# A change to a kernel

A Trainium2 kernel in raw Bass. Each change is traced through the code before it is run; then its result is given, and at the end why.

## The inputs

The reference program's inputs, by name, type and shape:

~~~text
x: float32 [32, 128, 1024]
ctx_4096: float32 [32, 128, 1024]
L0_xattn_Wq: float32 [128, 128]
L0_xattn_bq: float32 [128]
L0_xattn_Wk: float32 [128, 128]
L0_xattn_bk: float32 [128]
L0_xattn_Wv: float32 [128, 128]
L0_xattn_bv: float32 [128]
L0_xattn_Wo: float32 [128, 128]
L0_xattn_bo: float32 [128]
L0_xattn_gn_w: float32 [128]
L0_xattn_gn_b: float32 [128]
L1_xattn_Wq: float32 [1024, 1024]
L1_xattn_Aq: float32 [1024, 16]
L1_xattn_Bq: float32 [16, 1024]
L1_xattn_Wk: float32 [1024, 256]
L1_xattn_Ak: float32 [1024, 16]
L1_xattn_Bk: float32 [16, 256]
L1_xattn_Wv: float32 [1024, 256]
L1_xattn_Av: float32 [1024, 16]
L1_xattn_Bv: float32 [16, 256]
L1_xattn_Wo: float32 [1024, 1024]
L1_xattn_Ao: float32 [1024, 16]
L1_xattn_Bo: float32 [16, 1024]
~~~

## The kernel

This version passes the check below. Parts that the changes do not touch are left out, as marked.

~~~python
from contextlib import ExitStack
import concourse.bass as bass
from concourse import mybir
F32 = mybir.dt.float32
F32R = mybir.dt.float32r
BF16 = mybir.dt.bfloat16
ALU = mybir.AluOpType
ACT = mybir.ActivationFunctionType
AX_X = mybir.AxisListType.X
P = 128
BANK = 512
DMA = 16
def xattn_two_layers(nc, x, ctx_4096, ctx_turned, first_layer, wkv_in, w_units, factors_kv, factors_q, factors_o, out):
    B, E, L = x.shape
# ... lines 15 to 23 left out
    NQ = NKV // GQ
# ... lines 25 to 27 left out
    GB = 4
# ... lines 29 to 32 left out
    SCORE0 = float(E) ** -0.5
# ... lines 34 to 37 left out
    with ExitStack() as ctx:
# ... lines 39 to 41 left out
        def sb(name, shape, dt=F32):
            size = 4
            for n in shape[1:]:
                size *= n
            a = at[0]
            at[0] = a + (size + 31) // 32 * 32
            assert at[0] <= end, (name, at[0], end)
            return nc.alloc_sbuf_tensor_at(name, shape, dt, offset=a)
# ... lines 50 to 66 left out
        x_in[0] = sb("x_in0", [P, L])
        y_in[1] = sb("y_in1", [P, L])
        x_in[1] = sb("x_in1", [P, L])
        yT[1] = sb("yT1", [P, NC, 2, P], F32R)
        x_hi = sb("x_hi", [P, L], F32R)
        x_lo = sb("x_lo", [P, L], F32R)
        h_out = [sb(f"h_out{i}", [P, L]) for i in range(2)]
# ... lines 74 to 78 left out
        COLS = {"kv": 2 * KV, "q": HID, "o": HID}
        lora, lora_raw = {}, {}
        def factor_tiles(table, name, dt, *which):
# ... lines 82 to 102 stand in the diff
        bn = sb("bn", [P, 2, 6])
        st, st2, both_st, mv, dev, ve, rstd = (
            norm[:, 0:1], norm[:, 1:2], norm[:, 0:2], norm[:, 2:4], norm[:, 4:5], norm[:, 5:6], norm[:, 6:7])
        xbias, nm, gsc, gbi = ([norm[:, 8 + 2 * k + i:9 + 2 * k + i] for i in range(2)] for k in range(4))
# ... lines 107 to 114 left out
        SCORE_ROWS, STACK_ROWS, LSE_ROWS = slice(0, 3 * HD), slice(0, 3 * HD + 2), slice(3 * HD, 3 * HD + 2)
        BOTH_ROWS, THIRD_ROWS = slice(0, 2 * HD), slice(2 * HD, 3 * HD)
# ... lines 117 to 166 left out
        def f32(ap):
            return ap.bitcast(F32)
        wqT0, wkT0, woT0 = (w0T[:, i * P:(i + 1) * P] for i in range(3))
# ... lines 170 to 181 stand in the diff
            *(f"score_in{i}" for i in range(4)),
            "score_keys0", "score_keys1", *(f"again_in{i}" for i in range(4)), "rows_in0", "rows_in1", "v_in0", "v_in1", "sc_mm", "max", "neg", "exp",
# ... lines 184 to 187 left out
        CONST = {n: i + 1 for i, n in enumerate((
            "ident_zero", "mask_zero", "ident", "above", "mask", "half", "avg", "stats"))}
# ... lines 190 to 194 left out
        def unit_of(b):
            return FIRST_Q + b - 1
# ... lines 197 to 200 left out
        LATE_STATS = B - 3
# ... lines 202 to 215 left out
        def raw_out(n):
            return DMA * len(range(FIRST_O + (n - FIRST_O) % RAW, n + 1, RAW))
# ... lines 218 to 229 stand in the diff
        for n in range(NC):
            small["prep", n] = bank((4, 5, 0, 1)[n % 4])
            if n >= 4:
                small_freed["prep", n] = ("prep_merged", n - 3)
        for b in range(B - 1):
            small["kT", b] = bank(3)[:, 2 * P:4 * P]
            if b:
                small_freed["kT", b] = ("kT", b)
# ... lines 238 to 242 left out
        PRODUCT_SLOTS = {i: (m, part) for m, both in enumerate(((0, 1), (2, 3), (4, 5), (7, 8), (9, 10), (11, 12), (13, 15)))
                         for part, i in enumerate(both)}
# ... lines 245 to 248 left out
        LOG_GROUPS = ((0, 1, 2, 3), (4, 5), (6,), (7,))
# ... lines 250 to 368 left out
        def log_columns(chunk):
            first = LOG_GROUPS[chunk][0] % GB * GB * NQ
            return slice(first, first + GB * NQ * len(LOG_GROUPS[chunk]))
# ... lines 372 to 376 left out
            return bank(turn_bank(i)).rearrange("p (c n) -> p c n", c=GROUP)
        def op_part(m, part):
# ... lines 379 to 384 stand in the diff
                    name, count = small_freed[key]
                    pe.wait_ge(S[name], count)
                return small[key]
            def wait_yT(b, half):
                pe.wait_ge(S["yT_lo"], 2 * b + half + 1)
            def prep_product(n):
                m, c, half = units[n]
                ps = small_bank("prep", n)
# ... lines 393 to 397 left out
                pe.matmul(ps, lora[m][FACTOR_ROWS, c * P:(c + 1) * P],
                          lora[m][FACTOR_ROWS, HID + half * BANK:HID + (half + 1) * BANK],
                          start=True, stop=True).then_inc(S["prep_mm"], 1)
            def gram_products(b):
                if b:
                    pe.wait_ge(S["gram_m"], b)
                    pe.wait_ge(S["gram_h"], b)
# ... lines 405 to 409 left out
                m.then_inc(S["gram_mm"], 1)
            def kv_products(b, chunks):
                final = NC - 1
                for c in chunks:
                    if c == 0 and b:
                        pe.wait_ge(S["kv"], b)
                    if b == 0:
                        wait_yT(0, c // 4)
                        pe.wait_ge(S["wkv_lo_dve" if c in LOWER else "wkv_lo_pool"],
                                   (LOWER if c in LOWER else POOL_LOWER).index(c) + 1)
                    for part, w in ((0, wkv_hi), (0, wkv_lo), (1, wkv_hi)):
                        first = c == 0 and part == 0 and w is wkv_hi
                        m = pe.matmul(bank(2), yT[b % 2][:, c, part, :], w[:, c, :], start=first,
                                      stop=c == final and part == 1)
                    if c == final:
                        m.then_inc(S["kv_mm"], 1)
            def turn_gram(b):
                ps = small_bank("gram", b)
# ... lines 428 to 442 stand in the diff
                pe.wait_ge(S["gram"], b + 1)
                pe.matmul(ps[:, 0:P], gram[:], wkT0, start=True, stop=True).then_inc(S["t1_mm"], 1)
# ... lines 445 to 453 stand in the diff
                pe.matmul(ps[:, 0:P], att[:], woT0, start=True, stop=True).then_inc(S["n1_mm"], 1)
            def mix_product(b):
                ps = small_bank("mix", b)
                pe.wait_ge(S["n1"], b + 1)
                pe.matmul(ps[:, 0:P], wv0[:], n1[:], start=True, stop=True)
                pe.matmul(ps[:, P:P + 1], n1[:], bv_col, start=True, stop=True).then_inc(S["mix_mm"], 1)
            def turn_k(b):
                ps = small_bank("kT", b)
                pe.wait_ge(S["kv_keys"], b + 1)
                for c in range(KV // P):
                    m = pe.transpose(ps[:, c * P:(c + 1) * P], kv_sb[b % 2][:, c * P:(c + 1) * P], ident[:])
                m.then_inc(S["kT_mm"], 1)
            def mixed_x(b):
                if b == 0:
                    pe.wait_ge(S["prep_merged"], NC)
# ... lines 469 to 472 left out
                pe.wait_ge(S["mix_hi"], b + 1)
                for part, xs in ((0, x_hi), (0, x_lo), (1, x_hi)):
                    if part:
                        pe.wait_ge(S["mix_lo"], b + 1)
                    elif xs is x_hi:
                        pe.wait_ge(S["x_hi"], b + 1)
                    else:
                        pe.wait_ge(S["x_lo"], b + 1)
# ... lines 481 to 484 left out
                m.then_inc(S["mx_mm"], 1)
            def turn_h(i):
# ... lines 487 to 489 left out
                elif turn_bank(i) == 3:
                    pe.wait_ge(S["gram_m"], B)
                    pe.wait_ge(S["gram_h"], B)
                    pe.wait_ge(S["kT"], B - 1)
# ... lines 494 to 560 left out
            def scores(n):
                k, g = divmod(n, GQ)
                place = score_place[n]
                if n == 0:
                    pe.wait_ge(S["h"], B)
                    pe.wait_ge(S["kT"], B)
                    pe.wait_ge(S["ve"], B)
# ... lines 568 to 577 left out
            def turn_log(chunk):
# ... lines 579 to 587 left out
                for i in range(len(LOG_GROUPS[chunk])):
                    first = columns.start + i * GB * NQ
# ... lines 590 to 620 left out
            pe.wait_ge(S["const"], CONST["ident"])
# ... lines 622 to 628 left out
            prep_product(6)
            t1_product(0)
            kv_products(0, (0,))
# ... lines 632 to 637 stand in the diff
            kv_products(0, (7,))
            mix_product(0)
            for b in range(1, B):
                last = b == B - 1
                gram_products(b)
                kv_products(b, (0,))
                turn_gram(b)
                kv_products(b, (1,))
                t1_product(b)
# ... lines 647 to 652 stand in the diff
                    turn_h(0)
                kv_products(b, (4,))
                n1_product(b)
                kv_products(b, (5,))
# ... lines 657 to 665 stand in the diff
                    var_product(b - 1)
                kv_products(b, (7,))
                if last:
                    turn_h(3)
            mixed_x(B - 1)
            turn_k(B - 1)
            for w in range(END):
# ... lines 673 to 678 left out
                elif w < QUERY_SLOTS:
# ... lines 680 to 699 left out
        def scalar_program(act):
# ... lines 701 to 708 left out
            def round_yT(b, half=None):
                if b >= B:
                    return
                if b >= 2:
                    act.wait_ge(S["kv_mm"], b - 1)
                    act.wait_ge(S["gram_mm"], b - 1)
                act.wait_ge(S[f"yT_in{b % 2}"], DMA * (b // 2 + 1))
                of = yT_chunks(half)
                act.copy(yT[b % 2][:, of, 0, :], yT_in[b % 2][:, of, :]).then_inc(S["yT_hi"], 1)
            def prep_round(n):
# ... lines 719 to 724 left out
                act.wait_ge(S["prep_merged"], n + 1)
# ... lines 726 to 735 left out
            def begin_gram(b):
                if b:
                    act.wait_ge(S["gram_turn"], b)
                    act.wait_ge(S["gram_h"], b)
                act.wait_ge(S["gram_mm"], b + 1)
                act.copy(gram_mixed[:], bank(3)[:, P:2 * P]).then_inc(S["gram_m"], 1)
            def split_x(b):
                act.wait_ge(S[f"x_in{b % 2}"], DMA * (b // 2 + 1))
                if b:
                    act.wait_ge(S["mx_mm"], b)
                act.copy(x_hi[:], x_in[b % 2][:]).then_inc(S["x_hi"], 1)
            def sum_y(b):
                if b >= B:
                    return
                if b >= 2:
                    act.wait_ge(S["t1"], b - 1)
# ... lines 752 to 764 stand in the diff
            def softmax0(b):
                act.wait_ge(S["s_neg"], b + 1)
                act.activation(att[:], att[:], ACT.Exp, bias=att_stat[:, 1:2], scale=1.0,
# ... lines 768 to 774 stand in the diff
                if b >= 2:
                    act.wait_ge(S[f"h_out{b % 2}"], DMA * (b // 2))
                act.wait_ge(S["gbi"], b + 1)
                act.activation(h_out[b % 2][:], mixed_banks(b)[:], ACT.Identity, bias=gbi[b % 2],
                               scale=gsc[b % 2]).then_inc(S["h"], 1)
# ... lines 780 to 786 left out
            def evacuate_kT(b):
# ... lines 788 to 790 left out
                act.copy(kT_sb[b % 2][:, :, 0, :], small["kT", b][:, 0:KV].rearrange("p (q t) -> p q t", q=NQ)).then_inc(S["kT_hi"], 1)
# ... lines 792 to 811 left out
            def probabilities(n):
# ... lines 813 to 819 left out
                act.activation(probT[:, n % PROBS, :], again_bank(n), ACT.Exp, scale=SCORE1).then_inc(S["st_exp"], 1)
# ... lines 821 to 833 left out
            prep_round(0)
            begin_gram(0)
# ... lines 836 to 842 stand in the diff
            softmax0(0)
            round_yT(1, 0)
# ... lines 845 to 849 left out
            for b in range(1, B):
                last = b == B - 1
# ... lines 852 to 859 stand in the diff
                    write_h(b - 3)
                evacuate_kT(b - 1)
# ... lines 862 to 867 stand in the diff
                evacuate_n1(b)
                split_x(b)
                if b > 1 and unit_of(b - 1) < FIRST_O:
                    prep_round(unit_of(b - 1))
# ... lines 872 to 897 left out
        def vector_program(dve):
            def lower_part(m, rows, of):
                return dve.tensor_tensor(lora[m][rows, of], lora_raw[m][rows, of], f32(lora[m][rows, of]), ALU.subtract)
            def lower_a(m):
                dve.wait_ge(S["lora_a_hi"], 3)
                lower_part(m, A_LOWER, slice(0, HID)).then_inc(S["lora_a_lo"], 1)
            def lower_b(m):
                dve.wait_ge(S["lora_b_hi"], MODULES[m])
                lower_part(m, B_LOWER, slice(HID, HID + COLS[m])).then_inc(S["lora_b_lo"], 1)
            def rest_yT(b, half):
                if b >= B:
                    return
                dve.wait_ge(S["yT_hi"], 2 * b + half + 1 if b < 2 else b + 3)
                of = yT_chunks(half)
                dve.tensor_tensor(yT[b % 2][:, of, 1, :], yT_in[b % 2][:, of, :], f32(yT[b % 2][:, of, 0, :]),
                                  ALU.subtract).then_inc(S["yT_lo"], 1)
            def prep_merge(n):
                raw = raw_piece(n)
                if n < FIRST_Q:
                    if n % 2 == 0:
                        dve.wait_ge(S[f"wkv_in{n // 2}"], DMA)
                else:
                    dve.wait_ge(S[f"w_raw{raw_of(n)}"], raw_in(n))
                dve.wait_ge(S["prep_mm"], n + 1)
                dve.scalar_tensor_tensor(raw, small["prep", n], LORA_SCALE, raw, ALU.mult, ALU.add).then_inc(S["prep_merged"], 1)
            def begin_gram(b):
                if b:
                    dve.wait_ge(S["t1_mm"], b)
                dve.wait_ge(S["gram_m"], b + 1)
                dve.tensor_tensor(gram[:], bank(3)[:, 0:P], gram_mixed[:], ALU.add).then_inc(S["gram_h"], 1)
            def finish_gram(b):
                dve.wait_ge(S["gram_h"], b + 1)
                dve.wait_ge(S["gram_turn"], b + 1)
                dve.tensor_tensor(gram[:], small["gram", b][:, 0:P], gram[:], ALU.add).then_inc(S["gram"], 1)
# ... lines 932 to 938 stand in the diff
                dve.wait_ge(S["mx_mm"], b + 1)
                for half in range(2):
                    dve.bn_stats(bn[:, half, :], mixed_banks(b)[:, half * BANK:(half + 1) * BANK]).then_inc(S["bn"], 1)
                dve.wait_ge(S["bn"], 2 * (b + 1))
# ... lines 943 to 959 stand in the diff
                dve.tensor_scalar(ve, var, EPS, None, ALU.add).then_inc(S["ve"], 1)
            def norm_scale(b):
                if b >= 2:
                    dve.wait_ge(S["h"], b - 1)
                dve.wait_ge(S["pow"], b + 1)
                dve.tensor_scalar(gsc[b % 2], rstd, gnw_col, None, ALU.mult).then_inc(S["gsc"], 1)
# ... lines 966 to 978 stand in the diff
                dve.wait_ge(S["s_max"], b + 1)
                dve.tensor_scalar(att_stat[:, 1:2], att_stat[:, 0:1], -1.0, None, ALU.mult).then_inc(S["s_neg"], 1)
            def softmax0_end(b):
# ... lines 982 to 984 left out
                dve.tensor_scalar(att[:], att[:], att_stat[:, 3:4], None, ALU.mult).then_inc(S["att"], 1)
            def add_mix(b):
                ps = small["mix", b]
                dve.wait_ge(S["mix_mm"], b + 1)
                dve.tensor_tensor(mix[:], ps[:, 0:P], ident[:], ALU.add).then_inc(S["mix"], 1)
                dve.tensor_tensor(xbias[b % 2], ps[:, P:P + 1], bo_col, ALU.add).then_inc(S["xbias"], 1)
            def rest_mix(b):
                dve.wait_ge(S["mix_hi"], b + 1)
                dve.tensor_tensor(mix_split[:, 1, :], mix[:], f32(mix_split[:, 0, :]), ALU.subtract).then_inc(S["mix_lo"], 1)
            def split_hT(i):
                hi, lo = hT_tile(i)
                if i >= 8:
# ... lines 997 to 1002 left out
                    dve.tensor_scalar(hi, turned(i), 1.0, None, ALU.mult).then_inc(S["hT_hi"], 1)
                dve.wait_ge(S["hT_hi"], i + 1)
                dve.tensor_tensor(lo, turned(i), f32(hi), ALU.subtract).then_inc(S["hT_lo"], 1)
            def rest_kT(b):
                dve.wait_ge(S["kT_hi"], b + 1)
                dve.tensor_tensor(kT_sb[b % 2][:, :, 1, :], small["kT", b][:, 0:KV].rearrange("p (q t) -> p q t", q=NQ),
                                  f32(kT_sb[b % 2][:, :, 0, :]), ALU.subtract).then_inc(S["kT"], 1)
            def split_q(u):
# ... lines 1011 to 1013 left out
                if u == 0:
                    dve.wait_ge(S["mx_mm"], B)
# ... lines 1016 to 1021 left out
                dve.tensor_scalar(hi, made, 1.0, None, ALU.mult).then_inc(S["q_hi"], 1)
                dve.wait_ge(S["q_hi"], u + 1)
                dve.tensor_tensor(lo, made, f32(hi), ALU.subtract).then_inc(S["q_lo"], 1)
            def maxima(n):
# ... lines 1026 to 1037 left out
                dve.tensor_scalar(negs[:, n % RING, :], largest, -SCORE1, None, ALU.mult).then_inc(S["neg"], 1)
            def log_sums(chunk):
# ... lines 1040 to 1042 left out
                dve.scalar_tensor_tensor(top, part, 1.0 / SCORE1, top, ALU.mult, ALU.add).then_inc(S["lse"], 1)
# ... lines 1044 to 1056 left out
            def out_lo(m, half):
# ... lines 1058 to 1061 left out
                dve.tensor_tensor(wo[m][1][:, of, :], wo_raw[m][:, of, :], f32(wo[m][0][:, of, :]),
                                  ALU.subtract).then_inc(S["wo_lo"], 1)
            def split_op(pair, m):
# ... lines 1065 to 1078 left out
                dve.tensor_scalar(op_part(m, 0), tile, 1.0, None, ALU.mult).then_inc(S["op_hi"], 1)
                dve.wait_ge(S["op_hi"], PRODUCTS * pair + m + 1)
                dve.tensor_tensor(op_part(m, 1), tile, f32(op_part(m, 0)), ALU.subtract).then_inc(S["op_lo"], 1)
            def combine(pair, which):
                a11, a12, a21, a22 = (c_sb[:, i, :] for i in range(4))
                if which == 1:
                    dve.wait_ge(S["c"], 4 * pair + 4)
                    dve.wait_ge(S["op_lo"], PRODUCTS * pair + 1)
                    dve.tensor_tensor(a11, a11, a21, ALU.subtract).then_inc(S["comb"], 1)
                elif which == 2:
# ... lines 1089 to 1091 left out
                    dve.tensor_tensor(s2_sb[:], a22, a11, ALU.subtract).then_inc(S["comb"], 1)
                elif which == 3:
                    dve.wait_ge(S["comb"], 4 * pair + 2)
                    dve.tensor_tensor(a21, a21, a22, ALU.add).then_inc(S["comb"], 1)
                else:
                    dve.wait_ge(S["op_lo"], PRODUCTS * pair + 2)
                    dve.wait_ge(S["comb"], 4 * pair + 3)
                    dve.tensor_tensor(a12, a12, s2_sb[:], ALU.subtract).then_inc(S["comb"], 1)
            def add_out(pair, which):
# ... lines 1101 to 1108 left out
                if (pair, which) == LAST_PRODUCT:
                    for half, columns in enumerate(halves):
# ... lines 1111 to 1113 left out
                        dve.tensor_tensor(h_blk[block][:, columns], out_bank(pair, which - half)[:, columns],
                                          h_blk[block][:, columns], ALU.add).then_inc(S["o"], 1)
                else:
                    dve.wait_ge(S["o_mm"], products + which + 1)
                    dve.tensor_tensor(h_blk[block][:], made, h_blk[block][:], ALU.add).then_inc(S["o"], 1)
                    if (pair, which) == (PAIRS - 1, 4):
                        dve.wait_ge(S["h_blk3"], DMA * PAIRS)
                        dve.tensor_tensor(h_blk[3][:, halves[1]], made[:, halves[1]], h_blk[3][:, halves[1]],
                                          ALU.add).then_inc(S["o"], 1)
            def prep_lower(n):
                raw, hi, lo = prep_parts(n)
                dve.wait_ge(S["prep_hi"], n + 1)
                dve.tensor_tensor(lo, raw, f32(hi), ALU.subtract).then_inc(S["wkv_lo_dve"], 1)
            lower_b("kv")
            dve.wait_ge(S["lora_a_hi"], 1)
            lower_part("kv", A_LOWER, slice(0, BANK)).then_inc(S["lora_a_dve"], 1)
            rest_yT(0, 0)
            rest_yT(0, 1)
            prep_merge(0)
# ... lines 1133 to 1141 stand in the diff
            prep_merge(3)
            finish_gram(0)
            prep_merge(4)
            evacuate_t1(0)
            prep_merge(5)
# ... lines 1147 to 1152 stand in the diff
            prep_lower(7)
            rest_yT(1, 0)
            rest_yT(1, 1)
            add_mix(0)
            lower_a("q")
            for b in range(1, B):
                last = b == B - 1
                begin_gram(b)
                finish_gram(b)
                evacuate_t1(b)
                if b == 1:
# ... lines 1164 to 1169 stand in the diff
                if b == 1:
                    lower_b("q")
                partition_stats(b - 1)
                rest_yT(b + 1, 0)
                if last:
# ... lines 1175 to 1186 stand in the diff
                    norm_factors(b - 1)
                prep_merge(unit_of(b))
                if last:
                    split_hT(2)
                    norm_scale(b - 1)
                    split_hT(3)
            rest_kT(B - 1)
            partition_stats(B - 1)
            for w in range(END + 1):
# ... lines 1196 to 1199 left out
                if w == 2:
                    deviation(B - 1)
                if w == 3:
                    norm_factors(B - 1)
                if w == 4:
                    norm_scale(B - 1)
                if w == 5:
                    prep_merge(N_UNITS - 1)
# ... lines 1208 to 1246 left out
        def gpsimd_program(pool):
            pool.memset(ident[:], 0.0).then_inc(S["const"], 1)
            pool.memset(score_bias[:], 0.0).then_inc(S["const"], 1)
            pool.wait_ge(S["const"], CONST["ident_zero"])
            pool.affine_select(out=ident[:], in_=ident[:], compare_op=ALU.not_equal, fill=1.0, base=0,
                               pattern=[[-1, P]], channel_multiplier=1).then_inc(S["const"], 1)
            mask = score_bias[:].rearrange("p (b e) -> p b e", b=H0)
            pool.wait_ge(S["const"], CONST["mask_zero"])
            pool.affine_select(out=mask, in_=mask, compare_op=ALU.is_ge, fill=OFF_BLOCK, base=0,
                               pattern=[[-D0, H0], [0, D0]], channel_multiplier=1).then_inc(S["const"], 1)
            pool.wait_ge(S["const"], CONST["above"])
# ... lines 1258 to 1264 stand in the diff
                pool.wait_ge(S["prep_hi"], n + 1)
                pool.tensor_tensor(lo, raw, f32(hi), ALU.subtract).then_inc(S["wkv_lo_pool" if n < FIRST_Q else "prep_lo"], 1)
            def out_sum(made, a, b):
                for c in range(GROUP):
                    done = pool.tensor_tensor(made[:, c, :], a[:, c, :], b[:, c, :], ALU.subtract)
# ... lines 1270 to 1286 left out
            def power(b):
                pool.wait_ge(S["ve"], b + 1)
                pool.tensor_tensor(rstd, ve, minus_half[:], ALU.pow).then_inc(S["pow"], 1)
            def lower_a(m, first=0):
                of = slice(first, HID)
                pool.wait_ge(S["lora_a_hi"], {"kv": 2, "o": 4}[m])
                pool.tensor_tensor(lora[m][A_LOWER, of], lora_raw[m][A_LOWER, of], f32(lora[m][A_LOWER, of]),
                                   ALU.subtract).then_inc(S["lora_a_lo"], 1)
                pool.wait_ge(S["lora_a_lo"], MODULES[m])
            def lower_b(m):
                of = slice(HID, HID + COLS[m])
                pool.wait_ge(S["lora_b_hi"], MODULES[m])
                pool.tensor_tensor(lora[m][B_LOWER, of], lora_raw[m][B_LOWER, of], f32(lora[m][B_LOWER, of]),
                                   ALU.subtract).then_inc(S["lora_b_lo"], 1)
                pool.wait_ge(S["lora_b_lo"], MODULES[m])
# ... lines 1302 to 1315 stand in the diff
                if b == 2:
                    pool.wait_ge(S["x_lo"], b + 1)
                    lower_a("o")
                if b == 5:
                    pool.wait_ge(S["x_lo"], b + 1)
                    lower_b("o")
                if b > 1 and unit_of(b - 1) < FIRST_O:
                    prep_rest(unit_of(b - 1))
                if b - 1 >= LATE_STATS:
# ... lines 1325 to 1331 left out
        def sync_program(sp):
            def load_factor(m):
                sp.dma_start(lora_raw[m][FACTOR_ROWS, :], FACTORS[m]).then_inc(S[f"lora_in_{m}"], DMA)
            def load_yT(b):
                if b >= B:
                    return
                if b >= 2:
                    sp.wait_ge(S["yT_lo"], 2 * (b - 1))
                sp.dma_start(yT_in[b % 2][:], ctx_turned[b]).then_inc(S[f"yT_in{b % 2}"], DMA)
            def load_y(b):
                if b >= B:
                    return
                if b >= 2:
                    sp.wait_ge(S["ysum"], b - 1)
                sp.dma_start(y_in[b % 2][:], ctx_4096[b]).then_inc(S[f"y_in{b % 2}"], DMA)
            def load_x(b):
                if b >= B:
                    return
                if b >= 2:
                    sp.wait_ge(S["x_hi"], b - 1)
                    sp.wait_ge(S["x_lo"], b - 1)
# ... lines 1353 to 1362 left out
            def finish_unit(n):
                m, c, half = units[n]
                if m == "o":
                    sp.wait_ge(S["prep_merged"], n + 1)
# ... lines 1367 to 1374 left out
            def write_kv(b):
                sp.wait_ge(S["kv"], b + 1)
                sp.wait_ge(S["kT"], b + 1)
# ... lines 1378 to 1596 left out
def stacked(parts):
    import numpy as np
    (a0, b0) = parts[0]
    rank, cols = a0.shape[1], sum(b.shape[1] for _, b in parts)
    block = np.zeros((32, a0.shape[0] + cols), a0.dtype)
# ... lines 1602 to 1606 left out
    return np.concatenate([block] * 3)
def laid_out(inputs):
    import numpy as np
    w = {n[3:].replace("xattn_", ""): np.asarray(a) for n, a in inputs.items() if n.startswith("L1")}
    w0 = {n[3:].replace("xattn_", ""): np.asarray(a) for n, a in inputs.items() if n.startswith("L0")}
# ... lines 1612 to 1618 stand in the diff
        return rows.reshape(2, 4, 4, 32, -1).transpose(0, 2, 1, 3, 4).reshape(size, -1)
    halves_q = w["Wq"].reshape(size // P, P, 2, BANK).transpose(0, 2, 1, 3)
# ... lines 1621 to 1623 left out
    return {"x": inputs["x"], "ctx_4096": y, "ctx_turned": y.reshape(len(y), P, -1, P).transpose(0, 3, 2, 1),
            "first_layer": first, "wkv": wkv, "w_units": np.stack(units),
            "factors_kv": stacked([(w["Ak"], w["Bk"]), (w["Av"], w["Bv"])]), "factors_q": stacked([(w["Aq"], w["Bq"])]),
            "factors_o": stacked([(heads_last(w["Ao"]), w["Bo"])])}
def kernel(**inputs):
    import numpy as np
# ... lines 1630 to 1642 left out
~~~

## The check

Each version is built for the chip and then run in the instruction-level simulator with its race detector on. The run must end, and the outputs must be finite and agree with the reference within bounds. A version can fail by a data race, a semaphore race, a deadlock, NaN or inf, wrong values, a read of memory that it has not written, or a refusal by the build. The simulator fills memory that was never written with NaN and refuses most reads of bytes that still belong to an earlier tile.

## Change 1, to the kernel above

~~~diff
--- before.py
+++ after.py
@@ -82,21 +82,23 @@
             for m in which:
                 table[m] = sb(f"{name}_{m}", [P, HID + COLS[m]], dt)
         factor_tiles(lora, "lora", F32R, "kv", "o")
-        ones_avg = sb("ones_avg", [P, P])
-        first = sb("first", [P, 6 * P + 5])
-        w0T, wv0, bqk = first[:, 0:3 * P], first[:, 3 * P:4 * P], first[:, 4 * P:6 * P].rearrange("p (a n) -> p a n", a=2)
+        ones_avg = sb("ones_avg", [P, P], F32R)
+        first = sb("first", [P, 5 * P + 5])
+        w0T, wv0, bk_row = first[:, 0:3 * P], first[:, 3 * P:4 * P], first[:, 4 * P:5 * P]
         score_bias = sb("score_bias", [P, P])
-        bq_col, bv_col, bo_col, gnw_col, gnb_col = (first[:, 6 * P + i:6 * P + i + 1] for i in range(5))
-        bq_scaled = sb("bq_scaled", [P, 1])
+        bq_col, bv_col, bo_col, gnw_col, gnb_col = (first[:, 5 * P + i:5 * P + i + 1] for i in range(5))
+        bq_scaled = sb("bq_scaled", [P, 2])
         minus_half = sb("minus_half", [P, 1])
         y_sum = sb("y_sum", [P, 2])
         gram_mixed = sb("gram_mixed", [P, P])
         gram = sb("gram", [P, P])
         t1 = sb("t1", [P, P])
-        s_bq = sb("s_bq", [P, P])
+        y_keys = sb("y_keys", [P, P])
+        averaged = sb("averaged", [P, 2, 2 + P], F32R)
+        stat_sums = sb("stat_sums", [P, 2])
         att = sb("att", [P, P])
         n1 = sb("n1", [P, P])
-        mix = sb("mix", [P, P])
+        mix = n1
         mix_split = sb("mix_split", [P, 2, P], F32R)
         att_stat = sb("att_stat", [P, 4])
         norm = sb("norm", [P, 16])
@@ -170,12 +172,12 @@
         S = {n: ctx.enter_context(nc.semaphore(n)) for n in (
             "const", "y_in0", "y_in1", "yT_in0", "yT_in1", "x_in0", "x_in1", "w_raw0", "w_raw1", "w_raw2", "first_in", "lora_in_kv", "lora_in_q", "lora_in_o",
             *(f"wkv_in{i}" for i in range(4)), "lora_a_hi", "lora_b_hi", "lora_a_dve", "lora_a_lo", "lora_b_lo",
-            "bq_scaled", "score_bias",
+            "bq_scaled", "score_bias", "u_full", "u_hi", "u_lo", "u_mm", "u_low", "u_bias",
             "prep_mm", "prep_merged", "prep_hi", "wkv_lo_pool", "wkv_lo_dve", "prep_lo",
             "wo_out0", "wo_out1", "wo_out2",
-            "yT_hi", "yT_lo", "ysum", "gram_mm", "gram_m", "gram_h", "gram_turn", "gram", "t1_mm", "t1", "sbq",
+            "yT_hi", "yT_lo", "ysum", "gram_mm", "gram_m", "gram_h", "gram_turn", "gram", "t1_mm", "t1",
             "s_mm", "s_sb", "s_max", "s_neg", "s_exp", "s_rec", "att", "n1_mm", "n1", "mix_mm",
-            "mix", "mix_hi", "mix_lo", "xbias", "x_hi", "x_lo", "mx_mm", "bn", "agg", "st",
+            "mix", "mix_hi", "mix_lo", "xbias", "x_hi", "x_lo", "mx_mm", "bn", "agg", "st", "st_hi", "st_lo", "st_sum",
             "st1_mm", "dev", "nm", "st2", "st2_mm", "ve", "pow", "gsc", "gbi", "h", "kv_mm",
             "kv", "kv_keys", "kT_mm", "kT_hi", "kT", "h_out0", "h_out1", "kv_out0", "kv_out1", "stack_ones",
             "h_in0", "h_in1", "hT_mm", "hT_hi", "hT_lo", "q_mm", "q_hi", "q_lo", "q_out0", "q_out1",
@@ -218,12 +220,14 @@
         small_uses = []
         for b in range(B):
             small_uses += [(("gram", b), "gram", b + 1), (("t1", b), "t1", b + 1), (("s", b), "s_sb", b + 1),
+                           *([(("u", b), "u_bias", b + 1)] if b < 2 else []),
                            (("n1", b), "n1", b + 1), (("mix", b), "xbias", b + 1)]
             if b:
-                small_uses += [(("st", b - 1), "nm", b), (("prep", unit_of(b)), "prep_merged", unit_of(b) + 1)]
+                small_uses += [(("prep", unit_of(b)), "prep_merged", unit_of(b) + 1),
+                               (("st", b - 1), *(("u_bias", b + 2) if b + 1 < B else ("st_sum", b)))]
             if b - 1 >= LATE_STATS:
                 small_uses.append((("var", b - 1), "ve", b))
-        small_uses += [(("kT", B - 1), "kT", B), (("st", B - 1), "nm", B), (("var", B - 1), "ve", B),
+        small_uses += [(("kT", B - 1), "kT", B), (("st", B - 1), "st_sum", B), (("var", B - 1), "ve", B),
                        (("prep", N_UNITS - 1), "prep_merged", N_UNITS)]
         small = {key: bank(6 + i % 2) for i, (key, _, _) in enumerate(small_uses)}
         small_freed = {key: small_uses[i - 2][1:] for i, (key, _, _) in enumerate(small_uses) if i >= 2}
@@ -379,6 +383,8 @@
             return op[m][:, part, :, :].rearrange("p j n -> p (j n)")
         def yT_chunks(half):
             return slice(0, NC) if half is None else slice(4 * half, 4 * half + 4)
+        def averages(ps, of):
+            return ps[:, 0:2 * (2 + P)].rearrange("p (a n) -> p a n", a=2)[:, :, of]
         def tensor_program(pe):
             def small_bank(*key):
                 if key in small_freed:
@@ -428,15 +434,22 @@
                 pe.wait_ge(S["gram_m"], b + 1)
                 pe.transpose(ps[:, 0:P], gram_mixed[:], ident[:]).then_inc(S["gram_turn"], 1)
             def stats_product(b):
+                of = slice(0, 2 + P if b + 2 < B else 2)
                 ps = small_bank("st", b)
+                pe.wait_ge(S["st_lo"], b + 1)
+                if b + 2 < B:
+                    pe.wait_ge(S["u_lo"], b + 3)
+                pe.matmul(averages(ps, of), ones_avg[:], averaged[:, :, of], start=True, stop=True).then_inc(S["st1_mm"], 1)
+            def bias_product(b):
+                of = slice(2, 2 + P)
+                ps = small_bank("u", b)
                 pe.wait_ge(S["const"], CONST["stats"])
-                pe.wait_ge(S["st"], b + 1)
-                pe.wait_ge(S["st2"], b)
-                pe.matmul(ps[:, 0:2], ones_avg[:], both_st, start=True, stop=True).then_inc(S["st1_mm"], 1)
+                pe.wait_ge(S["u_lo"], b + 1)
+                pe.matmul(averages(ps, of), ones_avg[:], averaged[:, :, of], start=True, stop=True).then_inc(S["u_mm"], 1)
             def var_product(b):
                 ps = small_bank("var", b)
                 pe.wait_ge(S["st2"], b + 1)
-                pe.matmul(ps[:, 0:1], ones_avg[:], st2, start=True, stop=True).then_inc(S["st2_mm"], 1)
+                pe.matmul(ps[:, 0:1], f32(ones_avg[:]), st2, start=True, stop=True).then_inc(S["st2_mm"], 1)
             def t1_product(b):
                 ps = small_bank("t1", b)
                 pe.wait_ge(S["first_in"], DMA)
@@ -445,9 +458,7 @@
             def score_product(b):
                 ps = small_bank("s", b)
                 pe.wait_ge(S["t1"], b + 1)
-                pe.matmul(ps[:, 0:P], wqT0, t1[:], start=True, stop=False)
-                pe.wait_ge(S["sbq"], b + 1)
-                pe.matmul(ps[:, 0:P], s_bq[:], wkT0, start=False, stop=True).then_inc(S["s_mm"], 1)
+                pe.matmul(ps[:, 0:P], wqT0, t1[:], start=True, stop=True).then_inc(S["s_mm"], 1)
             def n1_product(b):
                 ps = small_bank("n1", b)
                 pe.wait_ge(S["att"], b + 1)
@@ -632,6 +643,7 @@
             prep_product(7)
             kv_products(0, (1,))
             score_product(0)
+            bias_product(0)
             kv_products(0, (2, 4, 3))
             kv_products(0, (6, 5))
             n1_product(0)
@@ -647,6 +659,8 @@
                 turn_k(b - 1)
                 kv_products(b, (2,))
                 score_product(b)
+                if b == 1:
+                    bias_product(1)
                 mixed_x(b - 1)
                 kv_products(b, (3,))
                 if last:
@@ -657,9 +671,9 @@
                 if last:
                     turn_h(1)
                 mix_product(b)
-                stats_product(b - 1)
                 kv_products(b, (6,))
                 prep_product(unit_of(b))
+                stats_product(b - 1)
                 if last:
                     turn_h(2)
                 if b - 1 >= LATE_STATS:
@@ -752,13 +766,21 @@
                 act.wait_ge(S[f"y_in{b % 2}"], DMA * (b // 2 + 1))
                 act.activation(lora["kv"][:, 0:HID] if b else x_hi[:], y_in[b % 2][:], ACT.Copy,
                                accum_out=y_sum[:, b % 2:b % 2 + 1]).then_inc(S["ysum"], 1)
-            def scale_bias(b):
-                if b:
-                    act.wait_ge(S["s_mm"], b)
-                else:
+            def scale_keys(b):
+                if b >= B:
+                    return
+                if b == 0:
                     act.wait_ge(S["first_in"], DMA)
                 act.wait_ge(S["ysum"], b + 1)
-                act.activation(s_bq[:], bqk[:, 0, :], ACT.Copy, scale=y_sum[:, b % 2:b % 2 + 1]).then_inc(S["sbq"], 1)
+                if b:
+                    act.wait_ge(S["u_lo"], b)
+                act.activation(y_keys[:], wkT0, ACT.Copy, scale=y_sum[:, b % 2:b % 2 + 1]).then_inc(S["u_full"], 1)
+                if b > 2:
+                    act.wait_ge(S["st1_mm"], b - 2)
+                elif b:
+                    act.wait_ge(S["u_mm"], b)
+                act.activation(averaged[:, 0, 2:2 + P], wkT0, ACT.Copy,
+                               scale=y_sum[:, b % 2:b % 2 + 1]).then_inc(S["u_hi"], 1)
             def round_mix(b):
                 act.wait_ge(S["mix"], b + 1)
                 act.copy(mix_split[:, 0, :], mix[:]).then_inc(S["mix_hi"], 1)
@@ -768,7 +790,7 @@
                                accum_out=att_stat[:, 2:3]).then_inc(S["s_exp"], 1)
             def evacuate_n1(b):
                 if b:
-                    act.wait_ge(S["mix_mm"], b)
+                    act.wait_ge(S["mix_lo"], b)
                 act.wait_ge(S["n1_mm"], b + 1)
                 act.copy(n1[:], small["n1", b][:, 0:P]).then_inc(S["n1"], 1)
             def write_h(b):
@@ -836,7 +858,7 @@
             prep_round(1)
             sum_y(0)
             prep_round(2)
-            scale_bias(0)
+            scale_keys(0)
             for n in range(3, NC):
                 prep_round(n)
             round_factor("q", False)
@@ -852,8 +874,8 @@
                 begin_gram(b)
                 if b == 1:
                     sum_y(1)
+                    scale_keys(1)
                     round_mix(0)
-                scale_bias(b)
                 if b == 2:
                     round_factor("o", False)
                 if b >= 3:
@@ -862,6 +884,7 @@
                 round_yT(b + 1)
                 softmax0(b)
                 sum_y(b + 1)
+                scale_keys(b + 1)
                 if last:
                     write_h(b - 2)
                     round_hT(0)
@@ -932,7 +955,7 @@
             def evacuate_t1(b):
                 dve.wait_ge(S["ysum"], b + 1)
                 dve.wait_ge(S["t1_mm"], b + 1)
-                dve.scalar_tensor_tensor(t1[:], bqk[:, 1, :], y_sum[:, b % 2:b % 2 + 1], small["t1", b][:, 0:P],
+                dve.scalar_tensor_tensor(t1[:], bk_row, y_sum[:, b % 2:b % 2 + 1], small["t1", b][:, 0:P],
                                          ALU.mult, ALU.add).then_inc(S["t1"], 1)
             def partition_stats(b):
                 dve.wait_ge(S["xbias"], b + 1)
@@ -943,17 +966,32 @@
                 dve.bn_aggr(mv, bn[:].rearrange("p a b -> p (a b)")).then_inc(S["agg"], 1)
                 dve.wait_ge(S["agg"], b + 1)
                 dve.tensor_scalar(st, mv[:, 0:1], xbias[b % 2], None, ALU.add).then_inc(S["st"], 1)
+                if b:
+                    dve.wait_ge(S["st1_mm"], b)
+                else:
+                    dve.wait_ge(S["const"], CONST["stats"])
+                dve.wait_ge(S["st"], b + 1)
+                dve.wait_ge(S["st2"], b)
+                dve.tensor_scalar(averaged[:, 0, 0:2], both_st, 1.0, None, ALU.mult).then_inc(S["st_hi"], 1)
+                dve.wait_ge(S["st_hi"], b + 1)
+                dve.tensor_tensor(averaged[:, 1, 0:2], both_st, f32(averaged[:, 0, 0:2]), ALU.subtract).then_inc(
+                    S["st_lo"], 1)
             def deviation(b):
-                mean = small["st", b][:, 0:1]
+                mean = stat_sums[:, 0:1]
                 dve.wait_ge(S["st1_mm"], b + 1)
+                if b:
+                    dve.wait_ge(S["nm"], b)
+                dve.tensor_reduce(stat_sums[:], averages(small["st", b], slice(0, 2)).rearrange("p a n -> p n a"), AX_X,
+                                  ALU.add).then_inc(S["st_sum"], 1)
+                dve.wait_ge(S["st_sum"], b + 1)
                 dve.tensor_tensor(dev, st, mean, ALU.subtract).then_inc(S["dev"], 1)
                 dve.tensor_tensor(nm[b % 2], xbias[b % 2], mean, ALU.subtract).then_inc(S["nm"], 1)
                 dve.wait_ge(S["dev"], b + 1)
                 dve.tensor_scalar(st2, dev, dev, mv[:, 1:2], ALU.mult, ALU.add).then_inc(S["st2"], 1)
             def norm_factors(b):
                 if b < LATE_STATS:
-                    dve.wait_ge(S["st1_mm"], b + 2)
-                    var = small["st", b + 1][:, 1:2]
+                    dve.wait_ge(S["st_sum"], b + 2)
+                    var = stat_sums[:, 1:2]
                 else:
                     dve.wait_ge(S["st2_mm"], b - LATE_STATS + 1)
                     var = small["var", b][:, 0:1]
@@ -966,13 +1004,28 @@
                 dve.wait_ge(S["nm"], b + 1)
                 dve.wait_ge(S["gsc"], b + 1)
                 dve.tensor_scalar(gbi[b % 2], nm[b % 2], gsc[b % 2], gnb_col, ALU.mult, ALU.add).then_inc(S["gbi"], 1)
-            def softmax0_begin(b):
+            def bias_scores(b):
+                if b >= B:
+                    return
+                upper, lower = (averages(small["st", b - 2] if b >= 2 else small["u", b], slice(2, 2 + P))[:, part, :]
+                                for part in range(2))
                 if b:
                     dve.wait_ge(S["n1_mm"], b)
                 else:
                     dve.wait_ge(S["score_bias"], 1)
+                if b >= 2:
+                    dve.wait_ge(S["st1_mm"], b - 1)
+                else:
+                    dve.wait_ge(S["u_mm"], b + 1)
+                dve.scalar_tensor_tensor(att[:], lower, bq_scaled[:, 1:2], score_bias[:], ALU.mult, ALU.add).then_inc(
+                    S["u_low"], 1)
+                dve.wait_ge(S["u_low"], b + 1)
+                dve.scalar_tensor_tensor(att[:], upper, bq_scaled[:, 1:2], att[:], ALU.mult, ALU.add).then_inc(
+                    S["u_bias"], 1)
+            def softmax0_begin(b):
+                dve.wait_ge(S["u_bias"], b + 1)
                 dve.wait_ge(S["s_mm"], b + 1)
-                dve.scalar_tensor_tensor(att[:], small["s", b][:, 0:P], SCORE0, score_bias[:],
+                dve.scalar_tensor_tensor(att[:], small["s", b][:, 0:P], SCORE0, att[:],
                                          ALU.mult, ALU.add).then_inc(S["s_sb"], 1)
                 dve.wait_ge(S["s_sb"], b + 1)
                 dve.tensor_reduce(att_stat[:, 0:1], att[:], AX_X, ALU.max).then_inc(S["s_max"], 1)
@@ -1133,9 +1186,10 @@
             prep_merge(1)
             dve.wait_ge(S["const"], CONST["mask"])
             dve.wait_ge(S["first_in"], DMA)
-            dve.tensor_scalar(bq_scaled[:], bq_col, SCORE0 * L, None, ALU.mult).then_inc(S["bq_scaled"], 1)
-            dve.wait_ge(S["bq_scaled"], 1)
-            dve.scalar_tensor_tensor(score_bias[:], bqk[:, 1, :], bq_scaled[:], score_bias[:],
+            for i, n in enumerate((L, P)):
+                dve.tensor_scalar(bq_scaled[:, i:i + 1], bq_col, SCORE0 * n, None, ALU.mult).then_inc(S["bq_scaled"], 1)
+            dve.wait_ge(S["bq_scaled"], 2)
+            dve.scalar_tensor_tensor(score_bias[:], bk_row, bq_scaled[:, 0:1], score_bias[:],
                                      ALU.mult, ALU.add).then_inc(S["score_bias"], 1)
             begin_gram(0)
             prep_merge(2)
@@ -1147,6 +1201,7 @@
             prep_merge(6)
             prep_merge(7)
             prep_lower(3)
+            bias_scores(0)
             softmax0_begin(0)
             prep_lower(5)
             softmax0_end(0)
@@ -1164,6 +1219,8 @@
                     rest_mix(0)
                 if b - 2 == LATE_STATS:
                     norm_scale(b - 2)
+                if b == 1:
+                    bias_scores(1)
                 softmax0_begin(b)
                 rest_kT(b - 1)
                 softmax0_end(b)
@@ -1175,12 +1232,13 @@
                     split_hT(0)
                 add_mix(b)
                 rest_yT(b + 1, 1)
-                if 0 <= b - 2 < LATE_STATS:
-                    norm_factors(b - 2)
-                deviation(b - 1)
                 if last:
                     split_hT(1)
                 rest_mix(b)
+                deviation(b - 1)
+                if 0 <= b - 2 < LATE_STATS:
+                    norm_factors(b - 2)
+                bias_scores(b + 1)
                 if 0 <= b - 2 < LATE_STATS:
                     norm_scale(b - 2)
                 if b - 1 >= LATE_STATS:
@@ -1258,7 +1316,7 @@
             pool.affine_select(out=mask, in_=mask, compare_op=ALU.is_ge, fill=OFF_BLOCK, base=D0 - 1,
                                pattern=[[D0, H0], [0, D0]], channel_multiplier=-1).then_inc(S["const"], 1)
             pool.memset(minus_half[:], -0.5).then_inc(S["const"], 1)
-            pool.memset(ones_avg[:], 1.0 / P).then_inc(S["const"], 1)
+            pool.memset(f32(ones_avg[:]), 1.0 / P).then_inc(S["const"], 1)
             pool.memset(norm[:], 0.0).then_inc(S["const"], 1)
             def prep_rest(n):
                 raw, hi, lo = prep_parts(n)
@@ -1302,14 +1360,25 @@
             def lower_x(b):
                 pool.wait_ge(S["x_hi"], b + 1)
                 pool.tensor_tensor(x_lo[:], x_in[b % 2][:], f32(x_hi[:]), ALU.subtract).then_inc(S["x_lo"], 1)
+            def lower_keys(b):
+                if b >= B:
+                    return
+                pool.wait_ge(S["u_full"], b + 1)
+                pool.wait_ge(S["u_hi"], b + 1)
+                pool.tensor_tensor(averaged[:, 1, 2:2 + P], y_keys[:], f32(averaged[:, 0, 2:2 + P]),
+                                   ALU.subtract).then_inc(S["u_lo"], 1)
             pool.wait_ge(S["const"], CONST["stats"])
             pool.wait_ge(S["yT_lo"], 2)
             lower_a("kv", BANK)
             pool.wait_ge(S["score_bias"], 1)
             for n in POOL_LOWER:
                 prep_rest(n)
+                if n == 2:
+                    lower_keys(0)
             lower_x(0)
+            lower_keys(1)
             for b in range(1, B):
+                lower_keys(b + 1)
                 if 0 <= b - 2 < LATE_STATS:
                     power(b - 2)
                 lower_x(b)
@@ -1612,7 +1681,7 @@
     y = np.asarray(inputs["ctx_4096"])
     size = y.shape[2]
     first = np.concatenate([w0["Wq"].T, w0["Wk"].T, w0["Wo"].T, w0["Wv"],
-                            np.broadcast_to(w0["bq"], (P, P)), np.broadcast_to(w0["bk"], (P, P)),
+                            np.broadcast_to(w0["bk"], (P, P)),
                             np.stack([w0[n] for n in ("bq", "bv", "bo", "gn_w", "gn_b")], axis=1)], axis=1)
     wkv = np.concatenate([w["Wk"], w["Wv"]], axis=1).reshape(size // P, P, -1).transpose(1, 0, 2)
     def heads_last(rows):
~~~

### Trace

1. Hunks in order.
- Buffers: `ones_avg` becomes F32R; `first` loses 128 columns (`bk_row` replaces `bqk`); `bq_scaled` is `[P, 2]`; `y_keys`, `averaged` and `stat_sums` are new; `s_bq` goes; `mix = n1`.
- Semaphores: six `u_*` and `st_hi/st_lo/st_sum` added, `sbq` removed.
- `small_uses`: `u` for b < 2 added; `prep` now precedes `st`; the release of `st` becomes `u_bias` or `st_sum`.
- PE: `stats_product` takes `averaged`; `bias_product` is new; `score_product` loses its second matmul; `stats_product(b - 1)` moves behind `prep_product(unit_of(b))`.
- ACT: `scale_keys` replaces `scale_bias`; `evacuate_n1` waits on `mix_lo`.
- DVE: `partition_stats` splits into high and low; `deviation` reduces into `stat_sums`; `bias_scores` is new; `rest_mix(b)` precedes `deviation(b - 1)`.
- Pool: f32 view in the memset; `lower_keys` added.
- Host: `first` loses `bq`.

2. Shapes. The host array `first` has 3P + P + P + 5 = 5P + 5 columns, matching `sb("first", [P, 5 * P + 5])`, and columns start at 5P. `averages` covers 2 * 130 = 260 fp32, within one 512-column bank. SBUF: the sum cannot be formed because most allocations are left out. Visible change per partition: -512 (`first`), +1040 (`averaged`), +512 - 512 (`y_keys` for `s_bq`), -512 (`mix`), +32 (`stat_sums`); 560 bytes of growth, so no total is claimed.

3. Is `mix = n1` safe? For b=0, `n1` is written, then `mix_product(0)` reads it twice and increments `mix_mm` on the second matmul; the Trainium skill's page on TensorE states that matmuls complete in program order. `add_mix` waits `mix_mm` before overwriting. `round_mix` and `rest_mix` read `mix`; `evacuate_n1(1)` waits `mix_lo` >= 1, and `rest_mix` had waited `mix_hi`. Both readers are therefore covered. The alias holds.

4. Who writes `averaged` before its first read? Key columns: `scale_keys(0)` writes the upper part (`u_hi` = 1), `lower_keys(0)` waits it and writes the lower (`u_lo` = 1), and `bias_product(0)` waits `u_lo` 1. Overwrites: `scale_keys(1)` waits `u_mm` 1, `scale_keys(2)` waits `u_mm` 2, `scale_keys(3)` waits `st1_mm` 1, which is `stats_product(0)`, the reader of keys 2. `y_keys` is protected by `u_lo` >= b. Statistic columns: `partition_stats(b)` waits `st1_mm` >= b and `st2` >= b; the first trip waits `CONST["stats"]`, which covers the memset of `norm`. Every reader is accounted for.

5. Does the start of the loop stall? In trip 1, ACT runs `sum_y(1)`, `scale_keys(1)` (needs `u_lo` 1, `u_mm` 1, both from before the loop), then `round_mix(0)`. Pool then runs `lower_keys(1)`, giving `u_lo` 2, so `bias_product(1)` can go; DVE reaches `bias_scores(1)` after `rest_mix(0)`. `scale_keys(2)` needs `u_lo` 2 and `u_mm` 2, both met; `lower_keys(2)` gives `u_lo` 3, which `stats_product(0)` waits for. The position of `split_x(0)` is left out, so that link is not checked further.

6. Are the small banks in PE order with valid releases? Indices: gram0 0, t1 1, s 2, u 3, n1 4, mix 5; gram1 6, t1 7, s 8, u 9, n1 10, mix 11, prep 12, st0 13; gram2 14, t1 15. PE issues mix, prep, st in that order. `t1` at 15 waits `u_bias` 3 for st0; `bias_scores(2)` gives it at the end of DVE trip 1, after `deviation(0)` read columns 0:2. `mix` at 5 waits `u_bias` 1. For early trips the rotation is sound.

7. What changes for `var`? It is appended when `b - 1 >= LATE_STATS`, with `LATE_STATS = B - 3`, so the first loop trip with it is b = B - 2 (key `("var", B - 3)`). In the old order the tail was mix, st, prep, var, so two entries back was `st`, released by `nm`. In the new order it is mix, prep, st, var. By `small_freed = {key: small_uses[i - 2][1:] ...}`, the release for `var` is now that of `prep`: `("prep_merged", unit_of(b) + 1)`.

8. Can PE meet that wait at b = B - 2? `var_product(b - 1)` calls `small_bank("var", b)` with its own argument, which executes `pe.wait_ge(S[name], count)`, here `prep_merged` >= `unit_of(B - 2) + 1`. Only DVE's `prep_merge` increments this, once per unit, so the count needs `prep_merge(unit_of(B - 2))` itself.

9. Where does DVE run it? In trip b the order is `deviation(b - 1)`, `norm_factors(b - 2)` where its range holds, `bias_scores(b + 1)`, `norm_scale(b - 2)`, then `if b - 1 >= LATE_STATS:` / `norm_factors(b - 1)`, and only then `prep_merge(unit_of(b))`. At b = B - 2, `norm_factors(B - 3)` takes the branch `dve.wait_ge(S["st2_mm"], b - LATE_STATS + 1)`, that is `st2_mm` >= 1.

10. Who raises `st2_mm`? Only `var_product`, whose matmul ends `.then_inc(S["st2_mm"], 1)`, and its first call is the one in step 8. PE waits there for `prep_merge(unit_of(B - 2))`; DVE waits in `norm_factors(B - 3)`, one call before it. Each wait blocks its engine's own stream. Could an earlier merge supply the count? Trips 1..B-3 merge units up to `unit_of(B - 3)`, giving exactly `unit_of(B - 2)`, one short; `prep_merge(N_UNITS - 1)` comes after the loop. Lines 238 to 242, after `small_freed`, are left out; the printed overrides touch only `("prep", n)` for n < NC and `("kT", b)`, neither of them this key.

11. Correction of step 6: its soundness stops at the first `var` trip. With B = 8, for instance, this is b = 6.

12. Remaining places. `var_product` uses `f32(ones_avg[:])` with an fp32 `st2`, so both operands share a dtype. `bias_scores` and `deviation` each read one PSUM tensor operand per instruction. `att` is rewritten only after `n1_mm` >= b. After the loop, two entries before `("var", B - 1)` is `kT`, so that later use has no such cycle.

13. Weighing: memory ordering and the start of the loop hold on the printed lines. The cycle of steps 7 to 10 involves no timing: PE needs `prep_merged`, which lies behind DVE's wait on `st2_mm`, which lies behind PE's wait. It is expected to stop every schedule in trip b = B - 2, before any output comparison.

Verdict before the run: it deadlocks (chance of passing: 3 in 100).

### Result

The version deadlocked.

~~~text
DeadlockException: Deadlock detected!
simulate(): machine quiescent with 12 timeline(s) still parked — deadlock:
  Core 0: DVE waits for PE, PE waits for DVE.
  Core 0: DVE is stuck at I-14831 (TensorScalarPtr, kernel.py:998): st2_mm (Sem177) is 0 and must be >= 1. PE I-2594 (Matmult, kernel.py:452) would add 1, but comes 1 instruction after I-2593, where PE is stuck; 2 more instructions would add to it.
  Core 0: PE is stuck at I-2593 (EventSemaphore, just before kernel.py:452): prep_merged (Sem132) is 37 and must be >= 38. DVE I-14834 (TensorScalarPtr, kernel.py:945) would add 1, but comes 2 instructions after I-14831, where DVE is stuck; 2 more instructions would add to it.
  Core 0: SP is stuck at I-18692 (DMACopy, kernel.py:1436): prep_merged (Sem132) is 37 and must be >= 38. DVE I-14834 (TensorScalarPtr, kernel.py:945) would add 1, but comes 2 instructi
~~~

## Trying a fix

Steps 7 to 10 found it: PE I-2593, before line 452, has `prep_merged` 37 of 38; DVE I-14831, line 998, has `st2_mm` 0 of 1. DVE must merge before `norm_factors(b - 1)`, keeping the changed bank order. SP waits behind; its text is cut.

~~~diff
--- before.py
+++ after.py
@@ -1242,7 +1242,7 @@
                 if 0 <= b - 2 < LATE_STATS:
                     norm_scale(b - 2)
+                prep_merge(unit_of(b))
                 if b - 1 >= LATE_STATS:
                     norm_factors(b - 1)
-                prep_merge(unit_of(b))
                 if last:
                     split_hT(2)
~~~

`prep_merge` waits for its weights and `prep_mm`; PE issues `prep_product(unit_of(b))` before `var_product(b - 1)`, so `prep_merged` reaches 38 and `st2_mm` can follow. The last trip has the same order and is cured too. No count or space changes. The left-out SP order could hold back the last unit's weights, and a race or wrong value in the unreached tail could still show; both look less likely than a pass. Chance of passing: 83 in 100.

The patched version passed the check.

The run confirms the reorder: the check passes, though the patched version was not run on a chip. It is a cure, because DVE now supplies the count before it waits on `st2_mm`; only call order changes, and all of the change stays. It gives up starting `norm_factors(b - 1)` ahead of the merge in the last two loop trips. The left-out SP order, which the forecast named as a risk, did not block the run.

## Why change 1 failed

The deciding rule follows from the code and the message: a wait blocks everything behind it on its own engine's stream. Before the change the entry two back from `var` was `st`, released by `nm`, which `deviation(b - 1)` raises ahead of `norm_factors(b - 1)`. A chip would hang too: the Trainium skill's page on debugging hangs lists unsatisfiable semaphore waits as a cause.

The trace in hindsight. The trace's forecast was right, and steps 7 to 10 decided it.

Step 2 is false in "560 bytes of growth": its own terms give 48, and with `averaged` rounded up by `sb` from 1040 to 1056 the true figure is 64 bytes.

Step 5 left the place of `split_x(0)` open, and step 10 left open whether lines 238 to 242 override the `var` entry. The failing run settles both in the trace's favour, since it reached the wait for 38; the patched version passed with those lines unchanged.

To carry over. When entries of a rotation list that derives each buffer's release from the entry two back are reordered, recompute the release of the moved entries and of the two entries behind them, and check that the engine raising each release does so before any wait of its own that depends, directly or through another engine, on that buffer's new user.
